# Masked multi-head graph attention followed by a tree-routed feed-forward layer

A Trainium2 kernel in raw Bass, and a series of changes to it. Each change is traced through the code, then its result is given.

The kernel runs 32 attention units, one per token tile and head. TensorE forms scores in a ring of four PSUM banks, VectorE masks them into `prob`, ScalarE applies the exponential, and TensorE transposes the result into one of two `turn_ps` banks. ScalarE copies even units and VectorE copies odd units into eight `slots`, from which `weighted_values` sums the values of four units at a time. A second part walks a list of tree nodes per token tile: TensorE multiplies by `w2` slices chosen at run time, and VectorE, or ScalarE with GpSimd, scales and adds the products. Semaphores placed by hand, such as `masked`, `exped`, `turned`, `moved` and `summed`, order all engines.

## The inputs

The reference program's inputs, by name, type and shape:

~~~text
x: float32 [512, 128]
adj: int32 [512, 512]
L0_gnn_h_neigh: float32 [512, 128]
L0_gnn_Wq: float32 [128, 128]
L0_gnn_bq: float32 [128]
L0_gnn_Wk: float32 [128, 128]
L0_gnn_bk: float32 [128]
L0_gnn_Wv: float32 [128, 128]
L0_gnn_bv: float32 [128]
L0_gnn_Wo: float32 [128, 128]
L0_gnn_bo: float32 [128]
L0_gnn_E: float32 [2, 128]
L0_ffn_w1s: float32 [255, 128]
L0_ffn_b1s: float32 [255]
L0_ffn_w2s: float32 [255, 128, 128]
L0_ffn_b2s: float32 [255, 128]
~~~

## The kernel

This version passes the check below. Parts that the changes do not touch are left out, as marked.

~~~python
from contextlib import ExitStack
import concourse.bass as bass
from concourse import mybir
F32 = mybir.dt.float32
I32 = mybir.dt.int32
F16 = mybir.dt.float16
BF16 = mybir.dt.bfloat16
AX_X = mybir.AxisListType.X
ALU = mybir.AluOpType
ACT = mybir.ActivationFunctionType
P = 128
N_TOK = 512
N_NEIGH = 512
D = 128
HEADS = 8
DH = D // HEADS
TILES = N_TOK // P
NT = N_NEIGH // P
UNITS = TILES * HEADS
DEPTH = 7
LEVELS = DEPTH + 1
NODES = 2 ** LEVELS - 1
NODES_PAD = 2 ** LEVELS
LEAVES = 2 ** DEPTH
LEAF0 = LEAVES - 1
EPS = 1e-5
MASKED = 1e9
SCALE = float(DH) ** -0.5
RING = 4
W2_PARTS = 4
HALF = 4
STEP = 2 * HALF
DVE_BANKS = (0, 2, 3, 5, 7)
ACT_BANKS = (1, 4, 6)
DVE_SUMS = 3
POOL_SUMS = 2
SUMS = DVE_SUMS + POOL_SUMS
BIAS_BANK = 7
SUMMED_AFTER = ((), (0, 1), (2,), (3,))
STORED_AFTER = ((), (), (0, 1), (2, 3))
LAG = 2
QUAD = 4
SLOTS = 2 * QUAD
V_COLS = 32
TINY = 1e-30
LATE = (2, 6)
WARM_UP = 12
PARTS = 3
SIDE = 2
BANDS = 4
BAND = P // BANDS
PRODUCTS = ((0, 0), (0, 1), (1, 2))
SPLIT_AT = 3 * (NODES_PAD // W2_PARTS)
Q_SLICES = ((0, P), (P, N_TOK))
TILE_SLICES = tuple((lo // P, hi // P) for lo, hi in Q_SLICES)
GROUPS = ((0, 2), (2, 4))
WQ, WK, WV, WO = 0, SIDE, 2 * SIDE, 2 * SIDE + 1
BQ, BK, EDGE = 0, SIDE, 2 * SIDE
BIASES = 2 * D + NODES
BV, BO, B1 = 0, D, 2 * D
def entry_registers(engine, name):
    return [engine.alloc_register(f"{name}{i}") for i in range(STEP)]
def first_entries(engine, entry, nodes, s):
    engine.reg_load(entry[HALF:], nodes[0:1, s * NODES_PAD:s * NODES_PAD + HALF])
def entries_ahead(nc, engine, entry, nodes, at):
    at = nc.s_assert_within(at + HALF, HALF, TILES * NODES_PAD + HALF - STEP,
                            skip_runtime_bounds_check_because="at is a multiple of STEP inside the lists")
    engine.reg_load(entry, nodes[0:1, bass.ds(at, STEP)])
def node_at(engine, entry, j):
    return engine.snap(entry[(j + HALF) % STEP], min_val=0, max_val=NODES)
def list_lengths(nc, engine, entries):
    _, lengths = nc.values_load_multi_w_load_instructions(
        entries[0:1, 0:TILES], engines=(engine,), min_val=STEP, max_val=NODES_PAD)
    return lengths
def tile_turns(eng, lengths, entry, nodes, turn, after):
    start = STEP
    for s in range(TILES):
        end = eng.snap(lengths[s] + start)
        if entry is not None:
            first_entries(eng, entry, nodes, s)
        with eng.Fori(start, end, STEP) as e:
            turn(s, e, e - start + s * NODES_PAD)
        after(s, end)
        start = end
def gnn_ffn_kernel(nc, x, adj, neigh_t, w_t, cols, rows, w1_t, w2_t, b2, x1_rows, out):
    with ExitStack() as ctx:
        def sb(name, shape, dt=F32):
            return ctx.enter_context(nc.sbuf_tensor(name, shape, dt))
        def ps(name):
            return ctx.enter_context(nc.psum_tensor(name, [P, 512], F32))
        def sem(name):
            return ctx.enter_context(nc.semaphore(name))
        def view(tensor, lo, size, dt, pattern, **dims):
            return tensor.rearrange("p a n -> p (a n)").bitcast(dt)[:, lo:lo + size].rearrange(pattern, **dims)
# ... lines 95 to 177 left out
        s_ps = ctx.enter_context(nc.psum_tensor("s_ps", [P, 4, 512], F32))
# ... lines 179 to 216 left out
        pos_ready, counts_moved, tokens_moved = sem("pos_ready"), sem("counts_moved"), sem("tokens_moved")
        tokens_sorted, counted, active_ready, ranked, chosen_ready, listed, lists_ready = (
            sem("tokens_sorted"), sem("counted"), sem("active_ready"), sem("ranked"), sem("chosen_ready"),
            sem("listed"), sem("lists_ready"))
        picked_ready, weighted, picked_split, weight_sorted, coef_ready, coef_turned, coef_t_ready = (
            sem("picked_ready"), sem("weighted"), sem("picked_split"), sem("weight_sorted"), sem("coef_ready"),
            sem("coef_turned"), sem("coef_t_ready"))
        x1_sorted, biased, bias_moved, acc_zero, zero_ready = (
            sem("x1_sorted"), sem("biased"), sem("bias_moved"), sem("acc_zero"), sem("zero_ready"))
        multiplied = [sem(f"multiplied{j}") for j in range(STEP)]
        added = [sem(f"added{i}") for i in range(len(DVE_BANKS))]
        scaled, pooled = ([sem(f"{what}{i}") for i in range(len(ACT_BANKS))] for what in ("scaled", "pooled"))
        tile_done, stored = sem("tile_done"), sem("stored")
        def emptied(j):
            return added[DVE_BANKS.index(j)] if j in DVE_BANKS else scaled[ACT_BANKS.index(j)]
        def moved_before(u):
            return (u + 1) // 2, u // 2
        block = ctx.enter_context(nc.Block())
        @block.sync
        def _(sp):
            sp.dma_start(x_sb[:], x.rearrange("(t p) d -> p t d", p=P)).then_inc(x_in, 16)
            sp.dma_start(msg[:], neigh_t).then_inc(neigh_in, 16)
            sp.dma_start(adj_sb, adj.rearrange("(t p) n -> p t n", p=P)).then_inc(adj_in, 16)
            sp.wait_ge(b2_zero, 1)
            sp.dma_start(b2_sb[:, 0, :], b2[0:P, :]).then_inc(b2_in, 16)
            sp.dma_start(b2_sb[0:NODES - P, 1, :], b2[P:NODES, :]).then_inc(b2_in, 16)
            sp.wait_ge(adj_in, 16)
            sp.wait_ge(w1_in, 16)
            per = NODES_PAD // W2_PARTS
            for i in range(W2_PARTS):
                n0, n1 = i * per, min((i + 1) * per, NODES)
                if n0 == SPLIT_AT:
                    sp.wait_ge(summed, UNITS // QUAD)
                sp.dma_start(w2[:, n0:n1, :], w2_t[:, n0 * D:n1 * D].rearrange("p (n o) -> p n o", o=D)
                             ).then_inc(w2_in[i], 16)
        @block.gpsimd
        def _(pool):
# ... lines 254 to 276 left out
            nc.gpsimd.memset(ones_h[:], 1.0).then_inc(consts2, 1)
            nc.gpsimd.memset(w2[:, NODES:NODES_PAD, :], 0.0).then_inc(consts2, 1)
            nc.gpsimd.memset(path[:], 0.0).then_inc(consts2, 1)
            nc.gpsimd.memset(before[:], 1.0).then_inc(consts2, 1)
# ... lines 281 to 284 left out
            nc.gpsimd.iota(count_row[:], [[1, N_TOK]], base=0, channel_multiplier=0,
                           allow_small_or_imprecise_dtypes=True).then_inc(consts2, 1)
            nc.gpsimd.iota(tile_row[:], [[P, TILES + 1]], base=0, channel_multiplier=0,
                           allow_small_or_imprecise_dtypes=True).then_inc(consts2, 1)
            nc.gpsimd.iota(node_col[:], [[P, 2]], base=-NODES, channel_multiplier=1,
                           allow_small_or_imprecise_dtypes=True).then_inc(consts2, 1)
            nc.gpsimd.iota(token_col[:], [[P, TILES]], base=0, channel_multiplier=1,
                           allow_small_or_imprecise_dtypes=True).then_inc(consts2, 1)
            for i, (t0, t1) in enumerate(GROUPS):
                pool.wait_ge(veps_ready, 3 + i)
# ... lines 295 to 300 left out
            for t in range(TILES):
                nc.gpsimd.indirect_dma_start(out=acc[:, 0, t, :], out_offset=None, in_=x1_rows,
                                             in_offset=bass.IndirectOffsetOnAxis(ap=token_s[:, t:t + 1], axis=0)
                                             ).then_inc(x1_sorted, 16)
            pool.wait_ge(lists_ready, 2)
            pool.wait_ge(acc_zero, SUMS - 1)
            def add_scaled(s, e, at):
                for i in range(len(ACT_BANKS)):
                    pool.wait_ge(scaled[i], e + STEP)
                    if i + POOL_SUMS < len(ACT_BANKS):
                        pool.wait_ge(pooled[i + POOL_SUMS], e)
                    if i >= POOL_SUMS:
                        pool.wait_ge(pooled[i - POOL_SUMS], e + STEP)
                    mine = acc[:, DVE_SUMS + i % POOL_SUMS, s, :]
                    nc.gpsimd.tensor_tensor(mine, mine, scaled_sb[:, i, :], ALU.add).then_inc(pooled[i], STEP)
            def store(s, end):
                for tile in STORED_AFTER[s]:
                    pool.wait_ge(tile_done, tile + 1)
                    nc.gpsimd.indirect_dma_start(out=out, out_offset=bass.IndirectOffsetOnAxis(
                        ap=token_s[:, tile:tile + 1], axis=0), in_=result[:, tile, :], in_offset=None
                                                 ).then_inc(stored, 16)
# ... lines 322 to 324 left out
        def _(act):
# ... lines 326 to 330 left out
            def keys(g):
                act.wait_ge(k_done, g + 1)
                nc.scalar.activation(k_0[:, g, :], score_ps[g], ACT.Identity, bias=col_sb[:, BK + g:BK + g + 1]
                                     ).then_inc(k_moved[g], 1)
                nc.scalar.activation(k_f[:, g, :], score_ps[g], ACT.Identity, bias=col_sb[:, BK + g:BK + g + 1]
                                     ).then_inc(k_moved[g], 1)
            def key_second(g):
                act.wait_ge(k_first[g], 2)
                nc.scalar.activation(k_1[:, g, :], k_r[:, g, :], ACT.Copy).then_inc(k_second[g], 1)
            def query(i, g, bank):
                lo, hi = Q_SLICES[i]
                act.wait_ge(q_done[i], (SIDE, g + 1)[i])
                nc.scalar.activation(q_f[:, g, lo:hi], bank, ACT.Identity, bias=bq_scaled[:, g:g + 1], scale=-SCALE
                                     ).then_inc(q_moved[i], 1)
            def query_first(i):
                lo, hi = Q_SLICES[i]
                act.wait_ge(q_moved[i], SIDE)
                nc.scalar.activation(q_st[:, 0, :, lo:hi], q_f[:, :, lo:hi], ACT.Copy).then_inc(q_first[i], 1)
            act.wait_ge(col_in, 16)
            keys(0)
            act.wait_ge(bq_ready, 1)
            for g in range(SIDE):
                query(0, g, turn_ps[1][:, g * P:(g + 1) * P])
            query_first(0)
            key_second(0)
            keys(1)
            def values_out(t):
                act.wait_ge(summed, 2 * (t + 1))
                nc.scalar.activation(o_t[:, (t % 2) * 2 * P:(t % 2 + 1) * 2 * P], o_ps[t % 2], ACT.Copy
                                     ).then_inc(o_out, 1)
            for u in range(UNITS + LAG):
                v = u - LAG
                if v >= 0 and v % 2 == 0:
                    act.wait_ge(turned, v + 1)
                    if v >= SLOTS:
                        act.wait_ge(summed, (v - SLOTS) // QUAD + 1)
                    nc.scalar.activation(slots[v % SLOTS], turn_ps[0][:], ACT.Copy).then_inc(moved[0], 1)
                if u < UNITS:
                    t, h = divmod(u, HEADS)
                    act.wait_ge(masked, u + 1)
                    nc.scalar.activation(prob[:, u % RING, :], prob[:, u % RING, :], ACT.Exp,
                                         bias=negmax[:, t, h:h + 1], scale=-1.0).then_inc(exped, 1)
                if u == 1:
                    key_second(1)
                if u == 2:
                    query(1, 0, misc_ps[:, P:])
                if u == 3:
                    query(1, 1, misc_ps[:, P:])
                    query_first(1)
                if u >= 13 and (u - 13) % HEADS == 0:
                    values_out((u - 13) // HEADS)
            values_out(TILES - 1)
            for i, (t0, t1) in enumerate(GROUPS):
# ... lines 384 to 393 left out
            act.wait_ge(zero_ready, 1)
            act.wait_ge(summed, UNITS // QUAD)
            for j in range(1, SUMS):
                nc.scalar.activation(acc[:, j], zero_col[:].unsqueeze(2).to_broadcast([P, TILES, D]), ACT.Copy
                                     ).then_inc(acc_zero, 1)
            act.wait_ge(picked_ready, 1)
            nc.scalar.activation(picked[:], picked[:], ACT.Abs).then_inc(weighted, 1)
            act.wait_ge(weighted, 1)
            nc.scalar.activation(picked[:], picked[:], ACT.Gelu).then_inc(weighted, 1)
            act.wait_ge(path_sorted, 1)
            nc.scalar.activation(path_s[:], s_ps[:, 2:4, :].rearrange("p b (s n) -> p (b s) n", n=NODES_PAD),
                                 ACT.Copy).then_inc(path_s_ready, 1)
            act.wait_ge(listed, 1)
            nc.scalar.activation(nodes[:, 0:TILES * NODES_PAD], s_ps[0:1, 0:2, :].rearrange("p a n -> p (a n)"), ACT.Copy,
                                 bias=float(NODES)).then_inc(lists_ready, 1)
            act.wait_ge(h_sorted, 1)
            nc.scalar.activation(hs_t[:], turn_ps[1][:], ACT.Copy).then_inc(hs_ready, 1)
            act.wait_ge(lists_ready, 2)
            lengths = list_lengths(nc, act.engine, entries)
            for c in range(2):
                act.wait_ge(coef_turned, c + 1)
                nc.scalar.activation(coef_t[:, c, :], (turn_ps[1], misc_ps)[c][:], ACT.Copy
                                     ).then_inc(coef_t_ready, 1)
            for i in range(len(ACT_BANKS)):
                act.sem_inc(scaled[i], STEP)
            entry = entry_registers(nc.scalar, "entry_act")
            def scale(s, e, at):
                for i, j in enumerate(ACT_BANKS):
                    if i and ACT_BANKS[i - 1] < HALF <= j:
                        entries_ahead(nc, nc.scalar, entry, nodes, at)
                    act.wait_ge(multiplied[j], e)
                    act.wait_ge(pooled[i], e)
                    nc.scalar.activation(scaled_sb[:, i, :], product_ps[j], ACT.Copy,
                                         scale=coef[:, s, bass.ds(node_at(nc.scalar, entry, j), 1)]
                                         ).then_inc(scaled[i], STEP)
            def move_biases(s, end):
                if s < len(GROUPS):
                    t0, t1 = GROUPS[s]
                    act.wait_ge(biased, s + 1)
                    nc.scalar.activation(acc[:, SUMS, t0:t1], misc_ps[:, t0 * D:t1 * D].rearrange(
                        "p (t d) -> p t d", d=D), ACT.Copy).then_inc(bias_moved, 1)
            tile_turns(nc.scalar, lengths, entry, nodes, scale, move_biases)
        @block.tensor
        def _(pe):
            def keep_busy(n):
                for _ in range(n):
                    nc.tensor.matmul(s_ps[:, 3, :], ones_h[:], count_row[:], start=True, stop=True)
            def transposes(bank, src, done, t0=0, t1=TILES):
                for t in range(t0, t1):
                    last = nc.tensor.transpose(bank[:, t * P:(t + 1) * P], src[:, t, :], ident[:])
                last.then_inc(done, 1)
            def queries(i, g, bank):
                lo, hi = Q_SLICES[i]
                nc.tensor.matmul(bank, w_sb[:, WQ + g, :], h_t[:, lo:hi], start=True, stop=True
                                 ).then_inc(q_done[i], 1)
# ... lines 449 to 453 left out
            pe.wait_ge(msg_ready, 1)
            nc.tensor.matmul(score_ps[0], w_sb[:, WK, :], msg[:], start=True, stop=True).then_inc(k_done, 1)
            pe.wait_ge(h_ready, 1)
            transposes(turn_ps[0], h_sb, h_turned, *TILE_SLICES[0])
            nc.tensor.matmul(score_ps[1], w_sb[:, WK + 1, :], msg[:], start=True, stop=True).then_inc(k_done, 1)
            pe.wait_ge(ht_ready, 1)
            for g in range(SIDE):
                queries(0, g, turn_ps[1][:, g * P:(g + 1) * P])
            for m in range(NT):
                last = nc.tensor.matmul(score_ps[2][:, m * D:(m + 1) * D], msg[:, m * P:(m + 1) * P],
                                        w_sb[:, WV, :], start=True, stop=True)
            last.then_inc(v_done, 1)
            pe.wait_ge(h_ready, 2)
            transposes(misc_ps, h_sb, h_turned, *TILE_SLICES[1])
            def scores(pair):
                units = (2 * pair, 2 * pair + 1)
                for u in units:
                    if u >= RING:
                        pe.wait_ge(masked, u - RING + 1)
                for u in units:
                    if u in (0, BANDS):
                        pe.wait_ge(k_first[u // BANDS], 2)
                        pe.wait_ge(k_third[u // BANDS], 1)
                        pe.wait_ge(k_moved[u // BANDS], 2)
                    if u == 1:
                        pe.wait_ge(k_moved[1], 2)
                    if u in (0, HEADS):
                        pe.wait_ge(q_first[u // HEADS], 1)
                        pe.wait_ge(q_second[u // HEADS], 1)
                        pe.wait_ge(q_third[u // HEADS], 1)
                    if u == 2:
                        pe.wait_ge(v_ready, 1)
                for i, (k, q) in enumerate(PRODUCTS):
                    for u in units:
                        t, h = divmod(u, HEADS)
                        g, band = divmod(h, BANDS)
                        rows = slice(band * BAND, (band + 1) * BAND)
                        ins = nc.tensor.matmul(score_ps[u % RING], q_st[rows, q, g, t * P:(t + 1) * P],
                                               k_st[rows, k, g, :], start=(i == 0), stop=(i == len(PRODUCTS) - 1))
                        if i == len(PRODUCTS) - 1:
                            ins.then_inc(scored, 1)
            def weighted_values(quad, m):
                t, g = divmod(quad, 2)
                if m == 0:
                    for i in range(2):
                        pe.wait_ge(moved[i], 2 * (quad + 1))
                    if quad == 0:
                        pe.wait_ge(v_ready, 1)
                    if quad == 2:
                        pe.wait_ge(q_moved[1], SIDE)
                    if g == 0 and t >= 2:
                        pe.wait_ge(o_moved, t - 1)
                for j in range(QUAD):
                    h = g * QUAD + j
                    last = nc.tensor.matmul(o_ps[t % 2][j * V_COLS:(j + 1) * V_COLS, g * P:(g + 1) * P],
                                            v_st[:, m, h, :], slots[(quad * QUAD + j) % SLOTS][:, m * P:(m + 1) * P],
                                            start=(m == 0), stop=(m == NT - 1))
                if m == NT - 1:
                    last.then_inc(summed, 1)
            def values_back(t):
                pe.wait_ge(o_out, t + 1)
                for g in range(2):
                    lo = ((t % 2) * 2 + g) * P
                    last = nc.tensor.transpose((aux_ps, misc_ps)[t % 2][:, (2 + g) * P:(3 + g) * P],
                                               o_t[:, lo:lo + P], ident[:])
                last.then_inc(o_back, 1)
            scores(0)
            scores(1)
            for u in range(UNITS):
                if u >= 2 and u % 2 == 0 and u + 2 < UNITS and u not in LATE:
                    scores(u // 2 + 1)
                if u >= QUAD + 1:
                    weighted_values(*divmod(u - QUAD - 1, NT))
                if u >= 14 and (u - 14) % HEADS == 0:
                    values_back((u - 14) // HEADS)
                pe.wait_ge(exped, u + 1)
                if u >= 2:
                    pe.wait_ge(moved[u % 2], moved_before(u)[u % 2])
                if u == 1:
                    pe.wait_ge(q_moved[0], SIDE)
                for m in range(NT):
                    last = nc.tensor.transpose(turn_ps[u % 2][:, m * P:(m + 1) * P],
                                               prob[:, u % RING, m * P:(m + 1) * P], ident[:])
                last.then_inc(turned, 1)
                if u in (1, 2):
                    if u == 1:
                        pe.wait_ge(ht_ready, 2)
                    else:
                        pe.wait_ge(q_moved[1], 1)
                    queries(1, u - 1, misc_ps[:, P:])
                if u in LATE:
                    scores(u // 2 + 1)
            for step in range(UNITS - QUAD - 1, UNITS):
                weighted_values(*divmod(step, NT))
            pe.wait_ge(o_moved, GROUPS[0][1])
            transposes(turn_ps[0], o_sb, o_turned, *GROUPS[0])
            values_back(TILES - 1)
            pe.wait_ge(consts2, 10)
            keep_busy(2)
            pe.wait_ge(o_moved, TILES)
            transposes(turn_ps[1], o_sb, o_turned, *GROUPS[1])
            keep_busy(1)
            for i, (t0, t1) in enumerate(GROUPS):
                pe.wait_ge(ot_ready, i + 1)
                for t in range(t0, t1):
                    last = nc.tensor.matmul((misc_ps, aux_ps)[i][:, t * D:(t + 1) * D], o_t[:, t * P:(t + 1) * P],
                                            w_sb[:, WO, :], start=True, stop=True)
                last.then_inc(projected, 1)
            for i, (t0, t1) in enumerate(GROUPS):
# ... lines 563 to 586 left out
            last.then_inc(placed, 1)
            def by_order(dst, s, values, stop=True):
                n = len(values(0))
                for t in range(TILES):
                    for i, value in enumerate(values(t)):
                        last = nc.tensor.matmul(dst, perm[:, t, s * P:(s + 1) * P], value,
                                                start=(t == 0 and i == 0), stop=(t == TILES - 1 and i == n - 1))
                return last
# ... lines 595 to 633 left out
            for t in range(TILES):
                for i in range(2):
                    last = nc.tensor.matmul(turn_ps[1][:], h_p[:, t, i, :], perm[:, t, :],
                                            start=(t == 0 and i == 0), stop=(t == TILES - 1 and i == 1))
            last.then_inc(h_sorted, 1)
            for i in range(W2_PARTS):
                pe.wait_ge(w2_in[i], 16)
            pe.wait_ge(b2_in, 32)
            pe.wait_ge(lists_ready, 2)
            lengths = list_lengths(nc, pe.engine, entries)
            pe.wait_ge(tokens_moved, 1)
            pe.wait_ge(hs_ready, 1)
            pe.wait_ge(coef_ready, 1)
            for c in range(2):
                transposes((turn_ps[1], misc_ps)[c], coef[:, :, c * P:(c + 1) * P], coef_turned)
            entry = entry_registers(nc.tensor, "entry_pe")
            def products(s, e, at):
                for j in range(STEP):
                    if j == HALF:
                        entries_ahead(nc, nc.tensor, entry, nodes, at)
                    pe.wait_ge(emptied(j), e)
                    if s == 0 and j == HALF:
                        pe.wait_ge(coef_t_ready, 2)
                    if j == BIAS_BANK and 1 <= s <= len(GROUPS):
                        pe.wait_ge(bias_moved, s)
                    nc.tensor.matmul(product_ps[j], hs_t[:, s * P:(s + 1) * P],
                                     w2[:, bass.ds(node_at(nc.tensor, entry, j), 1), :
                                        ].rearrange("p n o -> p (n o)"), start=True, stop=True
                                     ).then_inc(multiplied[j], STEP)
            def biases(s, end):
                if s < len(GROUPS):
                    pe.wait_ge(emptied(BIAS_BANK), end)
                    for tile in range(*GROUPS[s]):
                        for c in range(2):
                            last = nc.tensor.matmul(misc_ps[:, tile * D:(tile + 1) * D],
                                                    coef_t[:, c, tile * P:(tile + 1) * P], b2_sb[:, c, :],
                                                    start=(c == 0), stop=(c == 1))
                    last.then_inc(biased, 1)
            tile_turns(nc.tensor, lengths, entry, nodes, products, biases)
        @block.vector
        def _(dve):
            steps = [0]
            def then(ins):
                steps[0] += 1
                ins.then_inc(vstep, 1)
                dve.wait_ge(vstep, steps[0])
            def statistics(src, t0=0, t1=TILES):
                for t in range(t0, t1):
                    ins = nc.vector.bn_stats(stats[:, t, :], src[:, t, :])
                then(ins)
                for t in range(t0, t1):
                    ins = nc.vector.bn_aggr(mv[:, t, :], stats[:, t, :])
                then(ins)
                nc.vector.tensor_scalar(veps[:, t0:t1], mv[:, t0:t1, 1], EPS, None, ALU.add).then_inc(veps_ready, 1)
            def normalise(src, nth, t0=0, t1=TILES):
                dve.wait_ge(rstd_ready, nth)
                for t in range(t0, t1):
                    ins = nc.vector.tensor_scalar(h_sb[:, t, :], src[:, t, :], mv[:, t, 0:1],
                                                  rstd[:, t:t + 1], ALU.subtract, ALU.mult)
                ins.then_inc(h_ready, 1)
            def split(src, parts, done, at=0):
                for i in range(len(parts)):
                    nc.vector.tensor_copy(parts[i], src).then_inc(done, 1)
                    at += 1
                    if i < len(parts) - 1:
                        dve.wait_ge(done, at)
                        nc.vector.tensor_tensor(src, src, parts[i], ALU.subtract).then_inc(done, 1)
                        at += 1
                        dve.wait_ge(done, at)
            def mixed(out, part, side, whole):
                return nc.vector.scalar_tensor_tensor(out=out, in0=part, scalar=side[:, 0:1], in1=whole,
                                                      op0=ALU.mult, op1=ALU.add)
# ... lines 706 to 712 left out
            dve.wait_ge(col_in, 16)
            nc.vector.tensor_scalar(bq_scaled[:], col_sb[:, BQ:BQ + SIDE], -SCALE, None, ALU.mult).then_inc(bq_ready, 1)
            dve.wait_ge(x_in, 16)
            for t0, t1 in TILE_SLICES:
                statistics(x_sb, t0, t1)
            dve.wait_ge(neigh_in, 16)
            nc.vector.tensor_scalar(msg[:], msg[:], col_sb[:, EDGE:EDGE + 1], None, ALU.add).then_inc(msg_ready, 1)
            def turn_back(i, bank):
                lo, hi = Q_SLICES[i]
                dve.wait_ge(h_turned, i + 1)
                nc.vector.tensor_copy(h_t[:, lo:hi], bank).then_inc(ht_ready, 1)
            def keys_first(g):
                dve.wait_ge(k_moved[g], 2)
                mixed(k_st[:, 0, g, :], k_0[:, g, :], from_odd, k_f[:, g, :]).then_inc(k_first[g], 1)
                mixed(k_r[:, g, :], k_0[:, g, :], from_even, k_f[:, g, :]).then_inc(k_first[g], 1)
            def keys_third(g):
                dve.wait_ge(k_second[g], 1)
                dve.wait_ge(k_first[g], 2)
                mixed(k_st[:, 1, g, :], k_1[:, g, :], from_even, k_r[:, g, :]).then_inc(k_third[g], 1)
            def query_mixed(i):
                lo, hi = Q_SLICES[i]
                dve.wait_ge(q_first[i], 1)
                mixed(q_r[:, :, lo:hi], q_st[:, 0, :, lo:hi], from_odd, q_f[:, :, lo:hi]).then_inc(q_mixed[i], 1)
            def query_third(i):
                lo, hi = Q_SLICES[i]
                dve.wait_ge(q_second[i], 1)
                dve.wait_ge(q_mixed[i], 1)
                mixed(q_st[:, 2, :, lo:hi], q_st[:, 1, :, lo:hi], from_odd, q_r[:, :, lo:hi]).then_inc(q_third[i], 1)
            def masks(i):
                t0, t1 = TILE_SLICES[i]
                nc.vector.tensor_scalar(mask[:, t0:t1], adj_sb[:, t0:t1], 0.0, MASKED, ALU.is_equal, ALU.mult
                                        ).then_inc(mask_ready, 1)
# ... lines 745 to 760 left out
            nc.vector.tensor_tensor(v_st[:, :, :, 0:DH], score_ps[2].rearrange("p (m h c) -> p m h c", h=HEADS, c=DH),
                                    row_sb[:, BV:BV + D].rearrange("p (h c) -> p h c", c=DH).unsqueeze(1
                                    ).to_broadcast([P, NT, HEADS, DH]), ALU.add).then_inc(v_ready, 1)
            def normalise_values(t):
                dve.wait_ge(o_back, t + 1)
                nc.vector.tensor_scalar(psums[:, t, :], back_ps[t % 2][:, :, DH], TINY, None, ALU.max
                                        ).then_inc(o_scaled, 1)
                dve.wait_ge(o_scaled, 2 * t + 1)
                nc.vector.reciprocal(psums[:, t, :], psums[:, t, :]).then_inc(o_scaled, 1)
                dve.wait_ge(o_scaled, 2 * t + 2)
                nc.vector.tensor_tensor(o_sb[:, t, :].rearrange("p (h c) -> p h c", c=DH), back_ps[t % 2][:, :, 0:DH],
                                        psums[:, t, :].unsqueeze(2).to_broadcast([P, HEADS, DH]), ALU.mult
                                        ).then_inc(o_moved, 1)
            for u in range(UNITS + LAG):
                if u in (0, HEADS):
                    dve.wait_ge(mask_ready, 1 + u // HEADS)
                if u == 1:
                    keys_first(1)
# ... lines 779 to 786 left out
                if u == 7:
                    query_third(1)
                if u < UNITS:
                    t, h = divmod(u, HEADS)
                    dve.wait_ge(scored, u + 1)
                    if u >= RING:
                        dve.wait_ge(turned, u - RING + 1)
                    nc.vector.tensor_tensor_reduce(out=prob[:, u % RING, :], in0=score_ps[u % RING],
                                                   in1=mask[:, t, :], scale=1.0, scalar=0.5 * MASKED,
                                                   op0=ALU.add, op1=ALU.min,
                                                   accum_out=negmax[:, t, h:h + 1]).then_inc(masked, 1)
                v = u - LAG
                if v >= 0 and v % 2 == 1:
                    dve.wait_ge(turned, v + 1)
                    if v >= SLOTS:
                        dve.wait_ge(summed, (v - SLOTS) // QUAD + 1)
                    nc.vector.tensor_copy(slots[v % SLOTS], turn_ps[1][:]).then_inc(moved[1], 1)
                if u >= 15 and (u - 15) % HEADS == 0:
                    normalise_values((u - 15) // HEADS)
            normalise_values(TILES - 1)
            dve.wait_ge(x_biased, 1)
            for i, (t0, t1) in enumerate(GROUPS):
                dve.wait_ge(projected, i + 1)
                nc.vector.tensor_tensor(x1[:, t0:t1], x_sb[:, t0:t1], (misc_ps, aux_ps)[i][:, t0 * D:t1 * D
                                        ].rearrange("p (t d) -> p t d", d=D), ALU.add).then_inc(x1_ready, 1)
                dve.wait_ge(x1_ready, i + 1)
                statistics(x1, t0, t1)
            for i, (t0, t1) in enumerate(GROUPS):
                normalise(x1, 3 + i, t0, t1)
            dve.wait_ge(h_ready, 4)
            nc.vector.tensor_copy(h_p[:, :, 0, :], h_sb[:]).then_inc(h_split, 1)
# ... lines 818 to 867 left out
            dve.wait_ge(tokens_sorted, 1)
            nc.vector.tensor_copy(token_s[:], turn_ps[0][:, 0:TILES]).then_inc(tokens_moved, 1)
            dve.wait_ge(ranked, 1)
            then(nc.vector.tensor_copy(rank[:], misc_ps[:, 0:2 * TILES]))
# ... lines 872 to 879 left out
            then(nc.vector.tensor_scalar(turned_up[:], length, STEP - 1.0, None, ALU.add))
            nc.vector.tensor_scalar(entries[:], turned_up[:], -STEP, None, ALU.bitwise_and).then_inc(lists_ready, 1)
            dve.wait_ge(weighted, 2)
            split(picked[:], [picked_p[:, :, i, :] for i in range(PARTS)], picked_split)
# ... lines 884 to 887 left out
            for l in range(LEVELS):
                n = 2 ** l
                nc.vector.tensor_tensor(coef[:, :, n - 1:2 * n - 1], path_s[:, :, n - 1:2 * n - 1],
                                        weight_s[:, :, l:l + 1].to_broadcast([P, TILES, n]), ALU.mult)
            nc.vector.memset(coef[:, :, NODES:NODES_PAD], 0.0).then_inc(coef_ready, 1)
            dve.wait_ge(x1_sorted, 16 * TILES)
            dve.wait_ge(acc_zero, SUMS - 1)
            dve.wait_ge(lists_ready, 2)
            lengths = list_lengths(nc, dve.engine, entries)
            entry = entry_registers(nc.vector, "entry_dve")
            def add_up(s, e, at):
                for i, j in enumerate(DVE_BANKS):
                    if i and DVE_BANKS[i - 1] < HALF <= j:
# ... lines 901 to 904 left out
                    if i >= DVE_SUMS:
                        dve.wait_ge(added[i - DVE_SUMS], e + STEP)
                    mine = acc[:, i % DVE_SUMS, s, :]
                    nc.vector.scalar_tensor_tensor(
                        out=mine, in0=product_ps[j], scalar=coef[:, s, bass.ds(node_at(nc.vector, entry, j), 1)],
                        in1=mine, op0=ALU.mult, op1=ALU.add).then_inc(added[i], STEP)
            def sum_up(s, end):
                if not SUMMED_AFTER[s]:
                    return
                for i in range(len(DVE_BANKS) - DVE_SUMS, len(DVE_BANKS)):
                    dve.wait_ge(added[i], end)
                for i in range(len(ACT_BANKS) - POOL_SUMS, len(ACT_BANKS)):
                    dve.wait_ge(pooled[i], end)
                dve.wait_ge(bias_moved, min(s, len(GROUPS)))
                for tile in SUMMED_AFTER[s]:
                    nc.vector.tensor_reduce(result[:, tile, :], acc[:, :, tile, :].rearrange("p j d -> p d j"),
                                            AX_X, ALU.add).then_inc(tile_done, 1)
            tile_turns(nc.vector, lengths, entry, nodes, add_up, sum_up)
_INS = ("x", "adj", "neigh_t", "w_t", "cols", "rows", "w1_t", "w2_t", "b2")
def kernel(**inputs):
# ... lines 925 to 944 left out
    for name in _INS:
        a = np.ascontiguousarray(laid[name])
        arrays[f"in_{name}"] = a
        args.append(nc.dram_tensor(f"in_{name}", a.shape, mybir.dt.from_np(a.dtype), kind="ExternalInput").ap())
    args.append(nc.dram_tensor("x1_rows", (N_TOK, D), F32, kind="Internal").ap())
    args.append(nc.dram_tensor("out_x", (N_TOK, D), F32, kind="ExternalOutput").ap())
# ... lines 951 to 954 left out
~~~

## The check

Each version is built for the chip and then run in the instruction-level simulator with its race detector on. The run must end, and the outputs must be finite and agree with the reference within bounds. A version can fail by a data race (a PSUM bank conflict among them), a semaphore race, a deadlock, NaN or inf, wrong values, a read of memory that it has not written, or a refusal by the build. The simulator fills memory that was never written with NaN and refuses most reads of bytes that still belong to an earlier tile.

## Change 1, to the kernel above

~~~diff
--- before.py
+++ after.py
@@ -229,8 +229,6 @@
         tile_done, stored = sem("tile_done"), sem("stored")
         def emptied(j):
             return added[DVE_BANKS.index(j)] if j in DVE_BANKS else scaled[ACT_BANKS.index(j)]
-        def moved_before(u):
-            return (u + 1) // 2, u // 2
         block = ctx.enter_context(nc.Block())
         @block.sync
         def _(sp):
@@ -360,11 +358,12 @@
                                      ).then_inc(o_out, 1)
             for u in range(UNITS + LAG):
                 v = u - LAG
-                if v >= 0 and v % 2 == 0:
+                if v >= 0:
                     act.wait_ge(turned, v + 1)
                     if v >= SLOTS:
                         act.wait_ge(summed, (v - SLOTS) // QUAD + 1)
-                    nc.scalar.activation(slots[v % SLOTS], turn_ps[0][:], ACT.Copy).then_inc(moved[0], 1)
+                    nc.scalar.activation(slots[v % SLOTS][:, 0:2 * P], turn_ps[v % 2][:, 0:2 * P], ACT.Copy
+                                         ).then_inc(moved[0], 1)
                 if u < UNITS:
                     t, h = divmod(u, HEADS)
                     act.wait_ge(masked, u + 1)
@@ -496,7 +495,7 @@
                 t, g = divmod(quad, 2)
                 if m == 0:
                     for i in range(2):
-                        pe.wait_ge(moved[i], 2 * (quad + 1))
+                        pe.wait_ge(moved[i], QUAD * (quad + 1))
                     if quad == 0:
                         pe.wait_ge(v_ready, 1)
                     if quad == 2:
@@ -528,7 +527,8 @@
                     values_back((u - 14) // HEADS)
                 pe.wait_ge(exped, u + 1)
                 if u >= 2:
-                    pe.wait_ge(moved[u % 2], moved_before(u)[u % 2])
+                    for i in range(2):
+                        pe.wait_ge(moved[i], u - 1)
                 if u == 1:
                     pe.wait_ge(q_moved[0], SIDE)
                 for m in range(NT):
@@ -796,11 +796,11 @@
                                                    op0=ALU.add, op1=ALU.min,
                                                    accum_out=negmax[:, t, h:h + 1]).then_inc(masked, 1)
                 v = u - LAG
-                if v >= 0 and v % 2 == 1:
+                if v >= 0:
                     dve.wait_ge(turned, v + 1)
                     if v >= SLOTS:
                         dve.wait_ge(summed, (v - SLOTS) // QUAD + 1)
-                    nc.vector.tensor_copy(slots[v % SLOTS], turn_ps[1][:]).then_inc(moved[1], 1)
+                    nc.vector.tensor_copy(slots[v % SLOTS][:, 2 * P:], turn_ps[v % 2][:, 2 * P:]).then_inc(moved[1], 1)
                 if u >= 15 and (u - 15) % HEADS == 0:
                     normalise_values((u - 15) // HEADS)
             normalise_values(TILES - 1)
~~~

The change has ScalarE and VectorE each copy half the columns of every unit from `turn_ps` to `slots`, with new counts for `moved`. Two things are to be checked: whether ScalarE and VectorE are kept from accessing one bank of `turn_ps` at the same time, and whether the waits on `moved` cover both halves before `turn_ps` is overwritten and `slots` are read.

For each `v` ScalarE reads columns 0 to 255 of `turn_ps[v % 2]` and VectorE reads columns 256 to 511. Those 512 fp32 columns are 2048 bytes per partition, one PSUM bank. Both copies wait for `turned` to reach `v + 1`, and neither waits for the other's `moved`.

Take `v` = 0, in iteration `u` = 2. ScalarE has by then waited for `masked` 2, and its wait for `masked` 3 stands after its copy. VectorE raises `masked` to 3 and then copies. Nothing orders the two reads of `turn_ps[0]`, over all 128 partitions. The Trainium skill's page "PSUM — Partial Sum Buffer" states that two engines in one bank and quadrant at once raise a collision error, reads against reads and disjoint columns included. On the chip, too, the run could end with that error, and the colliding reads could return wrong data.

The counts hold. Every unit raises both semaphores by 1, so `QUAD * (quad + 1)` covers units through `4 * quad + 3`, and `u - 1` covers unit `u - 2`, the last user of the bank. The fault is the pair of unordered reads.

Verdict: it fails with a data race.

Result: the version failed with a data race.

~~~text
PsumBankConflict: PSUM bank conflict (core 0): Activation READ(turn_ps0) and the earlier DVE READ(turn_ps0) both use PSUM bank 4, partitions 0-31, and nothing orders them: the earlier instruction is DVE instruction #39 and engine Activation is only synchronized with DVE instructions through #35. Two engines may not access one 2048-byte PSUM bank within the same 32-partition quadrant at the same time, reads included and whether or not their bytes overlap (here partitions 0-127 on DVE and 0-127 on Activation): the bank is one single-ported RAM per partition and the hardware does not arbitrate. On trn2 the NEFF runs to completion and NRT reports TRAINIUM_NC_ERROR_TYPE_PSUM_COLLISION (NRT_EXEC_COMPLETED_WITH_ERR, code 1004), a colliding read can return corrupted data and a colliding Activation or DVE write is mostly dropped; measured for every pairing of a PE write, an Activation read or write and a DVE read or write in one block, clean across quadrants and across banks. Order the two with a semaphore wait, or put them on different banks. (neuron-cc's scheduler fences such pairs, in a pass concourse does not run; Tile serializes the accesses to each PSUM bank.)
[cut]
~~~

## Change 2, to the kernel above

~~~diff
--- before.py
+++ after.py
@@ -67,7 +67,14 @@
                             skip_runtime_bounds_check_because="at is a multiple of STEP inside the lists")
     engine.reg_load(entry, nodes[0:1, bass.ds(at, STEP)])
 def node_at(engine, entry, j):
-    return engine.snap(entry[(j + HALF) % STEP], min_val=0, max_val=NODES)
+    return engine.snap(entry[(j + HALF) % STEP], min_val=0, max_val=NODES * D) // D
+def list_entries(nc, engine, nodes, at):
+    at = nc.s_assert_within(at, 0, TILES * NODES_PAD - STEP,
+                            skip_runtime_bounds_check_because="at is a multiple of STEP inside the lists")
+    _, found = nc.values_load_multi_w_load_instructions(
+        nodes[0:1, bass.ds(at, STEP)], engines=(engine,), min_val=0, max_val=NODES * D,
+        skip_runtime_bounds_check_because="entries are D times node numbers, D times NODES past the list's end")
+    return found
 def list_lengths(nc, engine, entries):
     _, lengths = nc.values_load_multi_w_load_instructions(
         entries[0:1, 0:TILES], engines=(engine,), min_val=STEP, max_val=NODES_PAD)
@@ -405,7 +412,7 @@
                                  ACT.Copy).then_inc(path_s_ready, 1)
             act.wait_ge(listed, 1)
             nc.scalar.activation(nodes[:, 0:TILES * NODES_PAD], s_ps[0:1, 0:2, :].rearrange("p a n -> p (a n)"), ACT.Copy,
-                                 bias=float(NODES)).then_inc(lists_ready, 1)
+                                 bias=float(NODES * D), scale=float(D)).then_inc(lists_ready, 1)
             act.wait_ge(h_sorted, 1)
             nc.scalar.activation(hs_t[:], turn_ps[1][:], ACT.Copy).then_inc(hs_ready, 1)
             act.wait_ge(lists_ready, 2)
@@ -646,19 +653,17 @@
             pe.wait_ge(coef_ready, 1)
             for c in range(2):
                 transposes((turn_ps[1], misc_ps)[c], coef[:, :, c * P:(c + 1) * P], coef_turned)
-            entry = entry_registers(nc.tensor, "entry_pe")
+            w2_flat = w2[:].rearrange("p n o -> p (n o)")
             def products(s, e, at):
+                found = list_entries(nc, pe.engine, nodes, at)
                 for j in range(STEP):
-                    if j == HALF:
-                        entries_ahead(nc, nc.tensor, entry, nodes, at)
                     pe.wait_ge(emptied(j), e)
                     if s == 0 and j == HALF:
                         pe.wait_ge(coef_t_ready, 2)
                     if j == BIAS_BANK and 1 <= s <= len(GROUPS):
                         pe.wait_ge(bias_moved, s)
                     nc.tensor.matmul(product_ps[j], hs_t[:, s * P:(s + 1) * P],
-                                     w2[:, bass.ds(node_at(nc.tensor, entry, j), 1), :
-                                        ].rearrange("p n o -> p (n o)"), start=True, stop=True
+                                     w2_flat[:, bass.ds(found[j], D)], start=True, stop=True
                                      ).then_inc(multiplied[j], STEP)
             def biases(s, end):
                 if s < len(GROUPS):
@@ -669,7 +674,7 @@
                                                     coef_t[:, c, tile * P:(tile + 1) * P], b2_sb[:, c, :],
                                                     start=(c == 0), stop=(c == 1))
                     last.then_inc(biased, 1)
-            tile_turns(nc.tensor, lengths, entry, nodes, products, biases)
+            tile_turns(nc.tensor, lengths, None, nodes, products, biases)
         @block.vector
         def _(dve):
             steps = [0]
~~~

The change stores `D` times each node number in `nodes`, divides by `D` in `node_at`, and has TensorE load each step's entries with `list_entries` as offsets into `w2_flat`. Two things are to be checked: whether every reader of `nodes` turns an entry into its intended node, and whether `list_entries` loads the entries of the current step, with each slice inside `w2_flat`.

ScalarE's activation forms scale times input plus bias, so `nodes` now holds 128 times (input + 255), exactly `D` times the former entry. Former entries are whole numbers from 0 to 255, so the new ones are multiples of 128 up to 32640, exact in fp32. `node_at` allows values up to `NODES * D` and divides by `D`, which gives back the node as the column of `coef` for ScalarE and VectorE. TensorE uses `found[j]` undivided: node n occupies `D` = 128 columns of `w2_flat` from 128 n. Each reader gets its node.

`at` is `e - start + s * NODES_PAD`, so step k of tile `s` loads places 256 s + 8 k to 256 s + 8 k + 7, and `found[j]` is place `at + j`. ScalarE's bank `j` uses the same place: `first_entries` and `entries_ahead` put it in `entry[(j + HALF) % STEP]`. TensorE has waited for `lists_ready` 2. The largest `at` is 768 + 248 = 1016, the stated limit. The last slice ends at 32640 + 128 = 32768, which is 256 nodes times 128, so it stays inside `w2_flat`.

Verdict: it passes the check.

Result: the version passed the check.

## Change 3, on top of change 2

~~~diff
--- before.py
+++ after.py
@@ -43,7 +43,6 @@
 SLOTS = 2 * QUAD
 V_COLS = 32
 TINY = 1e-30
-LATE = (2, 6)
 WARM_UP = 12
 PARTS = 3
 SIDE = 2
@@ -472,8 +471,8 @@
             last.then_inc(v_done, 1)
             pe.wait_ge(h_ready, 2)
             transposes(misc_ps, h_sb, h_turned, *TILE_SLICES[1])
-            def scores(pair):
-                units = (2 * pair, 2 * pair + 1)
+            def scores(first, last):
+                units = range(first, last)
                 for u in units:
                     if u >= RING:
                         pe.wait_ge(masked, u - RING + 1)
@@ -524,13 +523,20 @@
                     last = nc.tensor.transpose((aux_ps, misc_ps)[t % 2][:, (2 + g) * P:(3 + g) * P],
                                                o_t[:, lo:lo + P], ident[:])
                 last.then_inc(o_back, 1)
-            scores(0)
-            scores(1)
+            scores(0, 2)
+            scores(2, QUAD)
             for u in range(UNITS):
-                if u >= 2 and u % 2 == 0 and u + 2 < UNITS and u not in LATE:
-                    scores(u // 2 + 1)
-                if u >= QUAD + 1:
-                    weighted_values(*divmod(u - QUAD - 1, NT))
+                quad, place = divmod(u, QUAD)
+                if quad > 0 and place == 2:
+                    weighted_values(quad - 1, 0)
+                    weighted_values(quad - 1, 1)
+                if place == 2 and QUAD < u + 2 < UNITS:
+                    scores(u + 2, u + 2 + QUAD)
+                if u == QUAD:
+                    scores(u + 2, u + QUAD)
+                if quad > 0 and place == 3:
+                    weighted_values(quad - 1, 2)
+                    weighted_values(quad - 1, 3)
                 if u >= 14 and (u - 14) % HEADS == 0:
                     values_back((u - 14) // HEADS)
                 pe.wait_ge(exped, u + 1)
@@ -548,10 +554,10 @@
                     else:
                         pe.wait_ge(q_moved[1], 1)
                     queries(1, u - 1, misc_ps[:, P:])
-                if u in LATE:
-                    scores(u // 2 + 1)
-            for step in range(UNITS - QUAD - 1, UNITS):
-                weighted_values(*divmod(step, NT))
+                if u == 2:
+                    scores(QUAD, QUAD + 2)
+            for m in range(NT):
+                weighted_values(UNITS // QUAD - 1, m)
             pe.wait_ge(o_moved, GROUPS[0][1])
             transposes(turn_ps[0], o_sb, o_turned, *GROUPS[0])
             values_back(TILES - 1)
@@ -806,8 +812,8 @@
                     if v >= SLOTS:
                         dve.wait_ge(summed, (v - SLOTS) // QUAD + 1)
                     nc.vector.tensor_copy(slots[v % SLOTS], turn_ps[1][:]).then_inc(moved[1], 1)
-                if u >= 15 and (u - 15) % HEADS == 0:
-                    normalise_values((u - 15) // HEADS)
+                if u >= 17 and (u - 17) % HEADS == 0:
+                    normalise_values((u - 17) // HEADS)
             normalise_values(TILES - 1)
             dve.wait_ge(x_biased, 1)
             for i, (t0, t1) in enumerate(GROUPS):
~~~

The change issues most `scores` four units at a time, regroups the `weighted_values` calls by quad, and moves `normalise_values` two units later. Two things are to be checked: whether every wait on `masked` in `scores` can be met by work that does not depend on later TensorE instructions, and whether `summed`, `o_back` and `o_moved` still reach each awaited count without a circular wait.

At `u` = 6, 10, ..., 26 TensorE issues `scores(u + 2, u + 2 + QUAD)` before unit `u`'s transposes. Its largest wait is for `masked` (u + 5) - 4 + 1 = u + 2, which VectorE gives at unit u + 1. That unit needs `scored` u + 2, from scores already issued, and `turned` u - 2, while transposes through unit u - 1 are issued. VectorE's earlier copies end at unit u - 3 and need `turned` u - 2. At `u` = 6, `query_third(1)` goes back through `q_first[1]` to queries issued at units 1 and 2. The calls at units 2 and 4 await at most `masked` 4, for units whose scores are issued before the loop. Nothing later on TensorE is needed.

Quad q, up to 6, is summed at unit 4q + 7 (quad 7 after the loop), from copies made in iterations up to 4q + 5. Copies that need `summed` q + 1 start in iteration 4q + 10.

For `t` up to 2, `values_out(t)` runs in iteration 8t + 13 and needs `summed` 2t + 2, issued at unit 8t + 11. `values_back(t)` at unit 8t + 14 follows scores needing at most `masked` 8t + 16; VectorE awaits `o_back` in iteration 8t + 17, after `masked` 8t + 16. `o_moved` 1 and 2, awaited at units 22 and 30, come from VectorE iterations 17 and 25. No circle forms.

Verdict: it passes the check.

Result: the version passed the check.

## Change 4, on top of change 2

~~~diff
--- before.py
+++ after.py
@@ -412,7 +412,7 @@
                                  ACT.Copy).then_inc(path_s_ready, 1)
             act.wait_ge(listed, 1)
             nc.scalar.activation(nodes[:, 0:TILES * NODES_PAD], s_ps[0:1, 0:2, :].rearrange("p a n -> p (a n)"), ACT.Copy,
-                                 bias=float(NODES * D), scale=float(D)).then_inc(lists_ready, 1)
+                                 bias=float(NODES)).then_inc(lists_ready, 1)
             act.wait_ge(h_sorted, 1)
             nc.scalar.activation(hs_t[:], turn_ps[1][:], ACT.Copy).then_inc(hs_ready, 1)
             act.wait_ge(lists_ready, 2)
~~~

The change makes ScalarE write `nodes` with a bias of `NODES` and no scale, where it wrote them with both multiplied by `D`. Two things are to be checked: whether `node_at` yields the column of `coef` that belongs to each entry, and whether `found[j]` in `products` is the offset in `w2_flat` at which that node's `D` columns begin.

`nodes` now holds the plain node number, input + 255, from 0 to 255. `node_at` still ends in `// D` with `D` = 128. Nodes 0 to 127 therefore give column 0 of `coef`, and nodes 128 to 255 give column 1. The column wanted for node n is n. The padding entry 255 should meet column 255, which `nc.vector.memset(coef[:, :, NODES:NODES_PAD], 0.0)` zeroes; it meets column 1 instead. ScalarE's `scale` multiplies by the wrong coefficient for every node other than 0.

`products` uses `found[j]` directly in `w2_flat[:, bass.ds(found[j], D)]`. Node n's columns begin at 128 n, but the slice now begins at n. For node 5 TensorE reads columns 5 to 132, which belong to nodes 0 and 1, where 640 to 767 are wanted. Only node 0 gets its own weights.

Every slice ends by column 255 + 128 = 383, inside the 32768 columns, and each entry passes `max_val=NODES * D`, so no bound stops it. Wrong weights times wrong coefficients are added into `acc`, and `result` takes wrong values.

Verdict: it gives wrong values.

Result: the version gave wrong values.

~~~text
output 0 (512, 128): relative error 1.468e+00 (under 2e-2 is asked for); farthest at (0, 94): -32.746578216552734 for 0.7981922626495361
~~~

## Change 5, on top of change 3

~~~diff
--- before.py
+++ after.py
@@ -537,8 +537,8 @@
                 if quad > 0 and place == 3:
                     weighted_values(quad - 1, 2)
                     weighted_values(quad - 1, 3)
-                if u >= 14 and (u - 14) % HEADS == 0:
-                    values_back((u - 14) // HEADS)
+                if u >= 15 and (u - 15) % HEADS == 0:
+                    values_back((u - 15) // HEADS)
                 pe.wait_ge(exped, u + 1)
                 if u >= 2:
                     pe.wait_ge(moved[u % 2], moved_before(u)[u % 2])
~~~

The change issues `values_back` inside the unit loop one unit later, at units 15, 23 and 31. Two things are to be checked: whether `o_back` reaches the count `normalise_values` awaits without TensorE first needing later VectorE work, and whether each half of `o_t` is read by `values_back` before `values_out` writes it again.

`values_back(t)` now stands at unit 8t + 15, behind the last two `weighted_values` calls of quad 2t + 2, which have no waits of their own. The heaviest wait on the way is at unit 8t + 14: scores for units 8t + 16 to 8t + 19, where issued, need `masked` 8t + 16. VectorE awaits `o_back` t + 1 in iteration 8t + 17, after raising `masked` to at least 8t + 16 and copying unit 8t + 15. `o_out` t + 1 comes from ScalarE's iteration 8t + 13, which needs `summed` 2t + 2 from unit 8t + 11. `o_moved` 1 and 2 are awaited at units 22 and 30, after the new units 15 and 23. No wait leads back to itself.

`o_t` has two halves, chosen by `t % 2`. `values_out(2)` rewrites the first half after `summed` 6, given at unit 27; `values_back(0)` stands at unit 15. `values_out(3)` awaits `summed` 8, given after the loop; `values_back(1)` stands at unit 23. The Trainium skill's page "TensorE: Matmul & The Clock Gate" says matmuls complete in program order, so those reads have ended before each rewrite.

Verdict: it passes the check.

Result: the version passed the check.
